# A change to a kernel

A Trainium2 kernel in raw Bass. Each change is traced through the code before it is run; then its result is given, and at the end why.

## The inputs

From the reference program:

~~~python
kernel_name = 'mk_gps_d2_gnn_r16_a26f34'
~~~

The reference program's inputs, by name, type and shape:

~~~text
x: float32 [3125, 256]
src: int32 [100000]
dst: int32 [100000]
edge_weight: float32 [100000]
L0_gnn_W_self: float32 [256, 256]
L0_gnn_W_neighbor: float32 [256, 256]
L0_gnn_bias: float32 [256]
L0_mix_W_qkv: float32 [256, 768]
L0_mix_b_qkv: float32 [768]
L0_mix_W_out: float32 [256, 256]
L0_mix_b_out: float32 [256]
L0_ffn_W1: float32 [256, 1024]
L0_ffn_b1: float32 [1024]
L0_ffn_Wg: float32 [1024, 8]
L0_ffn_bg: float32 [8]
L0_ffn_Wd: float32 [8, 1024, 256]
L0_ffn_bd: float32 [8, 256]
L1_gnn_weight: float32 [256, 256]
L1_gnn_bias: float32 [256]
L1_mix_Wq: float32 [256, 256]
L1_mix_bq: float32 [256]
L1_mix_Wk: float32 [256, 256]
L1_mix_bk: float32 [256]
L1_mix_Wv: float32 [256, 256]
L1_mix_bv: float32 [256]
L1_mix_Wo: float32 [256, 256]
L1_mix_bo: float32 [256]
L1_mix_W1: float32 [256, 1024]
L1_mix_b1: float32 [1024]
L1_mix_W2: float32 [1024, 256]
L1_mix_b2: float32 [256]
L1_mix_ln1_g: float32 [256]
L1_mix_ln1_b: float32 [256]
L1_mix_ln2_g: float32 [256]
L1_mix_ln2_b: float32 [256]
L1_ffn_Wg: float32 [256, 8]
L1_ffn_bg: float32 [8]
L1_ffn_W1: float32 [8, 256, 512]
L1_ffn_b1: float32 [8, 512]
L1_ffn_W2: float32 [8, 512, 256]
L1_ffn_b2: float32 [8, 256]
~~~

## The kernel

This version passes the check below. Parts that the changes do not touch are left out, as marked.

~~~python
import math
from contextlib import ExitStack
import concourse.bass as bass
from concourse import mybir
F32 = mybir.dt.float32
BF16 = mybir.dt.bfloat16
I32 = mybir.dt.int32
ALU = mybir.AluOpType
ACT = mybir.ActivationFunctionType
AX = mybir.AxisListType
N, E, D = 3125, 100000, 256
B = 125
NB = N // B
# ... lines 14 to 17 left out
CH = GS * GR
GL = 2
NTP = NT + CH + 1
MAXT = NT - CH + 1
H0, E0 = 1024, 8
# ... lines 23 to 28 left out
G = 5
NS = NB // G
HALVES = ((0, 3 * B), (3 * B, G * B))
# ... lines 32 to 38 stand in the diff
AP = 4
ALL = tuple(range(GR))
LO, HI = ALL[:GR // 2], ALL[GR // 2:]
MID = {"rows": ((0, LO),), "heads": ((0, HI),), "norm": ((1, LO),), "hidden": ((1, HI),),
# ... lines 43 to 45 left out
ds = bass.ds
def take(eng, sem, n=1):
    eng.wait_ge(sem, n)
    eng.sem_clear(sem)
class Chain:
    def __init__(self, eng, sem):
        self.eng, self.sem, self.n = eng, sem, 0
# ... lines 53 to 56 left out
    def restart(self):
        if self.n:
            self.eng.sem_clear(self.sem)
        self.n = 0
def program(nc, a, out):
    ctx = ExitStack()
    with ctx:
        def sb(name, shape, dt=F32):
            return ctx.enter_context(nc.sbuf_tensor(name, shape, dt))
        def sem(name):
            return ctx.enter_context(nc.semaphore(name))
        def pair(name):
            return [sem(name + "0"), sem(name + "1")]
        banks = [ctx.enter_context(nc.psum_tensor(f"bank{i}", [128, 512], F32)) for i in range(8)]
        ps_agg, ps_kv = banks[0], banks[7]
        ps_t, ps_h, ps_y = banks[1:3], banks[3:5], banks[5:7]
        ps_u = (banks[3], banks[4], banks[2], banks[7])
        feat0 = nc.dram_tensor("feat0", (N, D), F32).ap()
        feat1 = nc.dram_tensor("feat1", (N, D), F32).ap()
        rows_a = nc.dram_tensor("rows_a", (N, 2 * D), F32).ap()
        rows_b = nc.dram_tensor("rows_b", (N, 3 * D), F32).ap()
# ... lines 78 to 85 stand in the diff
        block_n = nc.dram_tensor("block_n", (NB, 1), I32).ap()
        ident = sb("ident", [128, 128])
        iota = sb("iota", [B, B])
        base = sb("base", [B, NB])
        base_col = sb("base_col", [NB, 1])
# ... lines 91 to 97 stand in the diff
        zero_r = sb("zero_r", [1, 512], BF16)
        dst_f = sb("dst_f", [B, NTP])
        w_f = sb("w_f", [B, NTP])
        src_i = sb("src_i", [B, NTP], I32)
        lo_tab = sb("lo_tab", [1, NB], I32)
# ... lines 103 to 107 left out
        idx_tail = sb("idx_tail", [B, 1], I32)
        dst_cur = sb("dst_cur", [B, CH])
        w_cur = sb("w_cur", [B, CH])
        dst_tail = sb("dst_tail", [B, 1])
        w_tail = sb("w_tail", [B, 1])
# ... lines 113 to 132 stand in the diff
        w_exp = [sb(f"w_exp{i}", [128, 2 * KC * H1]) for i in range(2)]
# ... lines 134 to 146 left out
        be = sb("be", [B, 2, D])
# ... lines 148 to 151 left out
        bias0 = bias_f[:, 0:4 * D]
# ... lines 153 to 174 stand in the diff
        y_big = xg[0:B, 0:NB, 0:D]
        msg = [cut(12800 + 1280 * j, 1280).rearrange("p (i n) -> p i n", i=G) for j in range(2)]
# ... lines 177 to 183 stand in the diff
        mv = sb("mv", [B, G, 2])
# ... lines 185 to 187 left out
        cum = cut(12700, G * E0).rearrange("p (i e) -> p i e", i=G)
# ... lines 189 to 192 left out
        def scratch(rows, at, n):
            return xg[0:rows, at:at + n, :].rearrange("p a b -> p (a b)")
        e_i32 = [scratch(TR, 4 * i, 4)[:, 0:TC * B].bitcast(I32) for i in range(2)]
        e_f32 = [scratch(TR, 8 + 4 * i, 4)[:, 0:TC * B] for i in range(3)]
        dig_lo, dig_hi = (cut(2560 + i * (NT // 2), NT // 2).bitcast(BF16) for i in range(2))
        oh_lo = [cut(2560 + NT + i * (DT * B // 2), DT * B // 2).bitcast(BF16)
# ... lines 199 to 205 stand in the diff
        l_x, l_edge, l_w0, l_wh, l_l1, l_c, l_bc, l_b1 = (
            sem(n) for n in ("x_loaded", "edges_loaded", "w_mix0_loaded", "w_hid0_loaded", "w_layer1_loaded",
                             "w_c_loaded", "biases_c_loaded", "b1_loaded"))
        const_full, edge_f_full, edge_ps_full, edge_ps_free = (
# ... lines 210 to 214 left out
        deg_full, deg_free, deg_ps_full = pair("degree_onehot_full"), pair("degree_onehot_free"), sem("degree_counted")
# ... lines 216 to 226 left out
        y_dve, y_free = pair("y_ps_full"), pair("y_ps_free")
# ... lines 228 to 237 left out
        y_stored = pair("results_landed")
# ... lines 239 to 241 left out
        rowa_full, rowa_free, rowa_in, rowa_used = (
# ... lines 243 to 259 stand in the diff
        loop_done = sem("projection_loop_done")
        dve_s, act_s = sem("vector_steps"), sem("scalar_steps")
        def rows(ap, s):
            return ap[ds(s * (G * B), G * B), :].rearrange("(i p) d -> p i d", p=B)
# ... lines 264 to 269 left out
        def by_part(ap):
            return ap.rearrange("(b p) d -> p b d", p=B)
# ... lines 272 to 281 left out
        @block.sync
# ... lines 283 to 289 stand in the diff
                sp.wait_ge((rowx_free, fout_free)[layer], 16)
                sp.wait_ge(scattered, 16 * (NB * (1, 3)[layer] + 1))
                for e in range(E0):
                    n = sp.value_load(pair_tab[0:1, e:e + 1], min_val=1, max_val=MAXP)
                    with sp.Fori(0, n) as t:
                        take(sp, xin_free)
                        sp.dma_start(x_in, pair_rows(sorted_in, e, t)).then_inc(xin_full, 16)
                take(sp, xin_free)
                sp.dma_start(x_in, pair_rows(sorted_in, 0, 0)).then_inc(xin_full, 16)
# ... lines 299 to 337 left out
            def x_rows(s):
                take(sp, xa_used)
                sp.dma_start(y, rows(feat0, s)).then_inc(xa_in, 16)
                sp.dma_start(x1, rows(a["x"], s)).then_inc(xa_in, 16)
# ... lines 342 to 357 stand in the diff
            with sp.Fori(0, NS) as s:
                take(sp, rowa_used)
                sp.dma_start(row_a, rows(rows_a, s)).then_inc(rowa_in, 16)
                take(sp, aggs_ready)
                sp.dma_start(agg_s[:, :, 0:D], rows(agg_rows0, s)).then_inc(rowa_in, 16)
# ... lines 363 to 373 stand in the diff
            sp.dma_start(w_h[:, :, :], wview(a["L1_mix_W1"])).then_inc(l_c, 16)
# ... lines 375 to 378 left out
            with sp.Fori(0, NS) as s:
                take(sp, q_full)
                sp.dma_start(rows(rows_b[:, 2 * D:3 * D], s), q1).then_inc(q_free, 16)
# ... lines 382 to 385 left out
            def nodes_in(s):
                take(sp, rowb_used)
                sp.dma_start(row_b, rows(rows_b, s)).then_inc(rowb_in, 16)
            def aggregates_in(s):
                take(sp, aggs_ready)
                take(sp, aggs_used)
# ... lines 392 to 398 stand in the diff
                nodes_in(p + 1)
                result_out(p)
# ... lines 401 to 423 stand in the diff
            chain(pool.memset(ident[:, :], 0.0))
# ... lines 425 to 431 stand in the diff
            chain(pool.affine_select(out=ident[:, :], in_=ident[:, :], compare_op=ALU.not_equal, fill=1.0,
                                     base=0, pattern=[[-1, 128]], channel_multiplier=1))
            pool.iota(iota[:, :], [[1, B]], base=0, channel_multiplier=0, allow_small_or_imprecise_dtypes=True)
            pool.iota(base[:, :], [[B, NB]], base=0, channel_multiplier=0, allow_small_or_imprecise_dtypes=True)
            chain(pool.iota(base_col[:, :], [[1, 1]], base=0, channel_multiplier=B, allow_small_or_imprecise_dtypes=True))
            pool.memset(dst_f[:, NT:], -1.0)
            pool.memset(w_f[:, NT:], 0.0)
# ... lines 439 to 445 stand in the diff
            take(pool, scratch_free)
            chain(pool.memset(xg[:, :, D:D + 1], 1.0))
            chain.restart()
            pool.wait_ge(feat0_stored, 80)
            pool.wait_ge(tables_loaded, 64)
            def indices(g):
                lo = pool.value_load(lo_tab[0:1, g % NB:g % NB + 1], min_val=0, max_val=NT - 1)
                pool.tensor_copy(idx_cur[g % 2][:, :], src_i[:, ds(lo, CH)]).then_inc(idx_full, 1)
            def gather(layer, b, feat):
# ... lines 455 to 457 left out
                for k in range(GR):
# ... lines 459 to 461 left out
                    for s in range(GS * k, GS * k + GS):
                        pool.indirect_dma_start(
                            xg[:, s, 0:D], None, feat,
                            bass.IndirectOffsetOnAxis(ap=idx_cur[g % 2][:, s:s + 1], axis=0)).then_inc(xg_full[s // GL], 16)
                with pool.Fori(0, n):
                    take(pool, tail_idx)
                    pool.indirect_dma_start(
                        xg[:, CH, 0:D], None, feat,
                        bass.IndirectOffsetOnAxis(ap=idx_tail[:, 0:1], axis=0)).then_inc(tail_full, 16)
            def expert_w(layer, e):
# ... lines 472 to 474 left out
                if layer == 0:
                    pool.dma_start(wd_sb[e % 2], a["L0_ffn_Wd"][e].rearrange("(j p) d -> p j d", p=128)).then_inc(full, 16)
                    pool.dma_start(be[:, e % 2, :], row(a["L0_ffn_bd"][e])).then_inc(full, 16)
                else:
                    pool.dma_start(w1e_sb[e % 2], wview(a["L1_ffn_W1"][e])).then_inc(full, 16)
                    pool.dma_start(w2e_sb[e % 2], a["L1_ffn_W2"][e].rearrange("(j p) d -> p j d", p=128)).then_inc(full, 16)
# ... lines 481 to 498 stand in the diff
                        expert_w(layer, e + 2)
            def scatter(n, src):
                take(pool, pos_full)
                for k in range(n):
                    for i in range(G):
                        pool.indirect_dma_start(
                            sorted_in, bass.IndirectOffsetOnAxis(ap=pos_cur[:, k, i:i + 1], axis=0),
                            src[:, i, :], None).then_inc(scattered, 16)
            def zero_tails(layer):
                take(pool, tails_known)
# ... lines 509 to 526 stand in the diff
            for e in range(2):
                expert_w(0, e)
# ... lines 529 to 546 stand in the diff
                gather(1, b, feat1)
                if b == NS:
# ... lines 549 to 563 stand in the diff
                return pe.matmul(o, w, r, start=first, stop=last, skip_group_check=not check)
            def zero(ps, cols, start, stop):
                return mm(ps[:, 0:cols], zero_w[:, :], zero_r[:, 0:cols], start, stop, False)
            def turn(ps, at, src, n=B):
                return pe.transpose(ps[:, at:at + n], src, ident[0:n, 0:n])
            def turn_rows(*srcs):
                for i in range(G):
                    take(pe, t_free[i % 2])
                    for n, src in enumerate(srcs):
                        for c in range(KC):
                            last = turn(ps_t[i % 2], B * (KC * n + c), src[:, i, 128 * c:128 * c + 128])
                    last.then_inc(t_act[i % 2], 1)
# ... lines 576 to 579 left out
            def at(k, i):
                return t4[:, k, B * i:B * i + B]
            pe.wait_ge(const_full, 1)
# ... lines 583 to 609 left out
            def aggregate(b, cols, layer, before, groups=ALL):
                landed = (b + layer * NB + 1) * (16 * GL)
                landed = landed if isinstance(landed, int) else pe.snap(landed)
                if groups[0] == 0:
                    take(pe, agg_free)
                for k in groups:
                    take(pe, oh_full[k])
                    for s in range(GS * k, GS * k + GS):
                        if s % GL == 0:
                            pe.wait_ge(xg_full[s // GL], landed)
# ... lines 620 to 623 left out
                if groups[-1] == GR - 1:
                    first = pe.value_load(cum_tab[0:1, ds(b, 1)], min_val=0, max_val=MAXT * NB)
                    n = pe.value_load(tail_n[0:1, ds(b, 1)], min_val=1, max_val=MAXT)
                    with pe.Fori(0, n) as c:
                        take(pe, tail_oh_full)
                        pe.wait_ge(tail_full, pe.snap((before + first + c + 1) * 16))
                        mm(ps_agg[0:B, 0:cols], oh[:, CH, :], xg[:, CH, 0:cols], False, False, False).then_inc(tail_free, 1)
# ... lines 631 to 653 left out
            def ranks():
# ... lines 655 to 659 left out
                mm(ps_t[0][0:B, E0 * G:E0 * G + E0], ones[0:B, :], cum[:, G - 1, :], True, True).then_inc(ps_full, 1)
            def experts(layer, w1, w2, n):
# ... lines 662 to 668 left out
                pe.wait_ge(routes_full, layer + 1)
# ... lines 670 to 672 left out
                for e in range(E0):
                    trips = pe.value_load(pair_tab[0:1, e:e + 1], min_val=1, max_val=MAXP)
                    pe.wait_ge(w_full[e % 2], loads(layer, e))
# ... lines 676 to 772 left out
            def project1(s):
                pe.wait_ge(nodes_full, s + 1)
# ... lines 775 to 839 left out
            def graph(b, plan):
# ... lines 841 to 843 left out
                for i in range(G):
                    turned(i)
                    take(pe, y_free[i % 2])
                    for c in range(KC):
                        last = mm(ps_y[i % 2][0:B, 0:D], at(c, i), wn[:, c, :], c == 0, c == 1)
# ... lines 849 to 855 stand in the diff
                beside("ranks", b, plan)
                ranks()
            with pe.Fori(0, NS - 1) as p:
# ... lines 859 to 864 left out
        def _(act):
# ... lines 866 to 891 left out
            def keep_aggregate(b, ap):
# ... lines 893 to 897 left out
                act.dma_start(ap[ds(b * B, B), :], agg_t[:, 0:cols]).then_inc(aggt_free, 16)
                chain.restart()
# ... lines 900 to 903 left out
# ... lines 904 to 914 stand in the diff
                for e in range(E0):
                    trips = act.value_load(pair_tab[0:1, e:e + 1], min_val=1, max_val=MAXP)
                    with act.Fori(0, trips):
# ... lines 918 to 925 left out
            with act.Fori(0, NS) as s:
# ... lines 927 to 937 left out
                act.activation(st[:, 3, :], st[:, 2, :], ACT.Sqrt).then_inc(act_out, 1)
# ... lines 939 to 946 left out
            def layer0(s, more):
# ... lines 948 to 959 left out
# ... lines 960 to 965 stand in the diff
# ... lines 966 to 969 left out
            with act.Fori(0, NS - 1) as s:
                layer0(s, AB)
# ... lines 972 to 979 stand in the diff
# ... lines 980 to 1013 left out
        def _(dve):
            chain = Chain(dve, dve_s)
            ts, tt, stt = dve.tensor_scalar, dve.tensor_tensor, dve.scalar_tensor_tensor
# ... lines 1017 to 1036 left out
            def norm(dst, src, g=None, beta=None):
                norm_sums(src)
                norm_rows(dst, src, g, beta)
# ... lines 1040 to 1049 left out
            dve.wait_ge(const_full, 1)
# ... lines 1051 to 1156 left out
            def tails(b, weighted):
# ... lines 1158 to 1160 left out
                with dve.Fori(0, n) as c:
                    at = nc.s_assert_within(dve.snap(lo + c + CH), 0, NTP - 1,
                                            skip_runtime_bounds_check_because="a block's last tile lies inside the table")
                    take(dve, tail_free)
                    dve.tensor_copy(idx_tail[:, :], src_i[:, ds(at, 1)]).then_inc(tail_idx, 1)
# ... lines 1166 to 1168 left out
                    if weighted:
                        ts(oh[:, CH, :], iota[:, :], dst_tail[:, 0:1], w_tail[:, 0:1],
                           ALU.is_equal, ALU.mult).then_inc(tail_oh_full, 1)
                    else:
                        ts(oh[:, CH, :], iota[:, :], dst_tail[:, 0:1], None, ALU.is_equal).then_inc(tail_oh_full, 1)
# ... lines 1174 to 1187 left out
            def attend0(s, more):
                take(dve, xa_in, 32)
                dve.sem_inc(v_full, 1)
                for i in range(G):
# ... lines 1192 to 1198 left out
                    if i < G - 1:
                        last.then_inc(y_free[i % 2], 1)
                chain(last)
                dve.sem_inc(y_free[0], 1)
# ... lines 1203 to 1245 left out
            dve.sem_inc(y_free[0], 1)
# ... lines 1247 to 1249 left out
            dve.sem_inc(y_free[1], 1)
# ... lines 1251 to 1272 left out
            def positions(s, masks):
                take(dve, ps_full)
                pr = ps_t[0][0:B, 0:E0 * G].rearrange("p (i e) -> p i e", i=G)
                chain(tt(lg[:, :, :], pr, cnt[:, :].unsqueeze(1).to_broadcast([B, G, E0]), ALU.add))
                chain(tt(cnt[:, :], cnt[:, :], ps_t[0][0:B, E0 * G:E0 * G + E0], ALU.add))
                dve.sem_inc(t_free[0], 1)
                for k, mask in enumerate(masks):
# ... lines 1280 to 1293 stand in the diff
                         pair_at[:, :].unsqueeze(1).to_broadcast([B, E0, MAXP]), ALU.is_ge))
                chain(dve.tensor_reduce(pairs_f[:, :], pair_msk[:, :, :], AX.X, ALU.add))
                chain(ts(pairs_f[:, :], pairs_f[:, :], 1.0, None, ALU.max))
                chain(dve.tensor_copy(pair_tab[:, :], pairs_f[0:1, :]))
                chain(dve.memset(before_f[:, :], 0.0))
                chain(dve.tensor_tensor_scan(before_f[:, 1:E0 + 1], ones[0:B, 0:E0], pairs_f[:, :], 0.0,
                                             ALU.mult, ALU.add))
# ... lines 1301 to 1315 stand in the diff
                    dve.wait_ge(w_full[e % 2], loads(layer, e))
# ... lines 1317 to 1335 stand in the diff
                        onehots(s * AB + AA * NS + i, True)
# ... lines 1337 to 1347 left out
                each(lambda i: tt(x1[:, i, :], ps_y[i % 2][0:B, 0:D], row_a[:, i, 0:D], ALU.add), y_dve, y_free)
                dve.sem_inc(rowx_full, 1)
                if not isinstance(s, int) or s < NS - 1:
                    dve.sem_inc(rowa_used, 1)
                hots(1)
# ... lines 1353 to 1359 stand in the diff
                degs(2)
# ... lines 1361 to 1363 left out
                chain(tt(lg[:, :, :], pg, bg_bc[:, :].unsqueeze(1).to_broadcast([B, G, 8]), ALU.add))
# ... lines 1365 to 1384 left out
                chain.restart()
            def nodes1(s):
# ... lines 1387 to 1404 stand in the diff
                dve.memset(v1[:, :, :, 128:129], 1.0)
                for i in range(G):
                    take(dve, h_dve[i % 2])
                    tt(row_a[:, i, :], ps_h[i % 2][0:B, :], bias1[:, 0:512], ALU.add).then_inc(h_free[i % 2], 1)
                    take(dve, y_dve[i % 2])
                    last = tt(v1[:, i, :, 0:128], ps_y[i % 2][0:B, 0:D].rearrange("p (c n) -> p c n", c=2),
                              bias1[:, 2 * D:3 * D].rearrange("p (c n) -> p c n", c=2), ALU.add)
                    if i < G - 1:
# ... lines 1413 to 1418 stand in the diff
                take(dve, act_out2[1])
                chain(stt(out=ek[:, :, D:2 * D], in0=row_a[:, :, D:2 * D], scalar=0.0, in1=ek[:, :, D:2 * D],
# ... lines 1421 to 1435 left out
            take(dve, deg_ps_full)
# ... lines 1437 to 1453 stand in the diff
            dve.sem_inc(loop_done, 1)
            dve.sem_inc(rowb_used, 1)
            dve.sem_inc(fout_free, 16)
# ... lines 1457 to 1462 left out
            chain(last)
# ... lines 1464 to 1471 stand in the diff
                for j, groups in plan.get(stage, ()):
# ... lines 1473 to 1507 left out
            def graph(s, b, plan):
# ... lines 1509 to 1514 left out
                for i in range(G):
                    last = ts(agg_s[:, i, 0:D], agg_s[:, i, 0:D], rs[:, i:i + 1], None, ALU.mult)
                chain(last)
                dve.sem_inc(v_full, 1)
                for j, groups in plan.get("aggs", ()):
# ... lines 1520 to 1527 stand in the diff
                chain(stt(out=row_a[:, :, 0:D], in0=row_a[:, :, 0:D], scalar=0.0, in1=row_a[:, :, D:2 * D],
                          op0=ALU.max, op1=ALU.add))
# ... lines 1530 to 1536 stand in the diff
                pg = ps_t[0][0:B, 0:8 * G].rearrange("p (i e) -> p i e", i=G)
                chain(tt(lg[:, :, :], pg, bg_bc[:, :].unsqueeze(1).to_broadcast([B, G, 8]), ALU.add))
# ... lines 1539 to 1549 left out
            with dve.Fori(0, NS - 1) as p:
                mixer(p * AP + NQ, MID)
                graph(p, p * AP + NQ, MID)
# ... lines 1553 to 1582 stand in the diff
L1_mix_b1 L1_mix_W2 L1_mix_b2 L1_mix_ln1_g L1_mix_ln1_b L1_mix_ln2_g L1_mix_ln2_b L1_ffn_Wg L1_ffn_bg
# ... lines 1584 to 1598 left out
~~~

## The check

Each version is built for the chip and then run in the instruction-level simulator with its race detector on. The run must end, and the outputs must be finite and agree with the reference within bounds. A version can fail by a data race, a semaphore race, a deadlock, NaN or inf, wrong values, a read of memory that it has not written, or a refusal by the build. The simulator fills memory that was never written with NaN and refuses most reads of bytes that still belong to an earlier tile. The race detector takes semaphore waits and drains, with what follows from them, as order. Queue order serves between TensorE's matmuls and transposes, except in the row-tile case below; on another engine it does not order a compute instruction's write after an earlier compute instruction's read, whatever the distance. It also counts as data races, when nothing orders them, two engines on one PSUM bank and 32-partition quadrant, reads included; two matmuls from different row tiles of one tiling mode into one bank and quadrant; and two Pool instructions in which different Q7 cores both read or both write the same 16 partitions, the cores being counted from each operand's start partition. A wait on an engine's compute instruction covers its earlier compute instructions. Most reads of SBUF or PSUM bytes last written under another tensor's name are refused, padding included.

## Change 1, to the kernel above

~~~diff
--- before.py
+++ after.py
@@ -32,7 +32,6 @@
 PT = 2 * B
 MAXP = -(-N // PT)
 CAP = N + PT
-ALLP = 2 * N // PT + E0
 DT = 20
 TAIL = G * B + PT
 AA, AB = 1, 5
@@ -78,8 +77,8 @@
         agg_rows0 = nc.dram_tensor("agg_rows0", (N, D), F32).ap()
         agg_rows1 = nc.dram_tensor("agg_rows1", (N, D + 1), F32).ap()
         rows_x = nc.dram_tensor("rows_x", (N, D), F32).ap()
-        sorted_in = nc.dram_tensor("sorted_in", (E0 * CAP, D), F32).ap()
-        sorted_out = nc.dram_tensor("sorted_out", (ALLP * PT, D), F32).ap()
+        sorted_in = nc.dram_tensor("sorted_in", (E0 * CAP, D + 1), F32).ap()
+        expert_rows = nc.dram_tensor("expert_rows", (N, D), F32).ap()
         tile_min = nc.dram_tensor("tile_min", (TR, TC), F32).ap()
         tile_max = nc.dram_tensor("tile_max", (TR, TC), F32).ap()
         block_lo = nc.dram_tensor("block_lo", (NB, 1), I32).ap()
@@ -91,7 +90,8 @@
         ones = sb("ones", [128, B])
         below = sb("below", [B, B])
         next_col = sb("next_col", [B, 1])
-        zeros = sb("zeros", [B, D])
+        pad_rows = sb("pad_rows", [B, D + 1])
+        id_tab = sb("id_tab", [B, NB])
         region = sb("region", [B, E0])
         pair_at = sb("pair_at", [B, MAXP])
         zero_w = sb("zero_w", [1, 128], BF16)
@@ -113,20 +113,15 @@
         xg = sb("xg", [B, CH + 1, D + 1])
         oh = sb("oh", [B, CH + 1, B])
         inv_out = sb("inv_out", [B, NB])
-        pos_f = sb("pos_f", [B, 2, NB])
-        pos_up = sb("pos_up", [B, 2, NB])
-        pos_out = sb("pos_out", [B, 2, NB])
-        pos_tab = sb("pos_tab", [B, 2, NB], I32)
         pos_cur = sb("pos_cur", [B, 2, G], I32)
-        pos_get = [sb(f"pos_get{j}", [B, 2, G], I32) for j in range(2)]
         p_tab = sb("p_tab", [B, NB])
-        p_cur = sb("p_cur", [B, G])
+        ids_next = sb("ids_next", [B, 2])
+        ids_cur = sb("ids_cur", [B, 2], I32)
         cnt = sb("cnt", [B, E0])
         count = sb("count", [B, E0])
         pair_msk = sb("pair_msk", [B, E0, MAXP])
         pairs_f = sb("pairs_f", [B, E0])
         before_f = sb("before_f", [B, E0 + 1])
-        shift = sb("shift", [B, E0])
         before_tab = sb("before_tab", [1, E0], I32)
         tail_tab = sb("tail_tab", [1, E0], I32)
         pair_tab = sb("pair_tab", [1, E0], I32)
@@ -153,22 +148,22 @@
         bias1 = bias_f[:, 4 * D:7 * D]
         bc = bias
         bg_bc = sb("bg_bc", [B, E0])
-        arena = sb("arena", [128, 19020])
+        arena = sb("arena", [128, 19085])
         def cut(at, n, parts=B):
             return arena[0:parts, at:at + n]
         row_a = cut(0, 2560).rearrange("p (i n) -> p i n", i=G)
         row_b = cut(2560, 3840).rearrange("p (i n) -> p i n", i=G)
-        x1, y, f_out = (cut(n, 1280).rearrange("p (i n) -> p i n", i=G) for n in (6400, 7680, 8960))
-        x_in = cut(8960, PT // B * D).rearrange("p (i n) -> p i n", i=2)
-        y_out = cut(8960 + PT // B * D, PT // B * D).rearrange("p (i n) -> p i n", i=2)
+        x1, f_out = (cut(n, 1280).rearrange("p (i n) -> p i n", i=G) for n in (6400, 8965))
+        y_ids, r_ids = (cut(n, G * (D + 1)).rearrange("p (i n) -> p i n", i=G) for n in (7680, 17800))
+        y, r_out = y_ids[:, :, 0:D], r_ids[:, :, 0:D]
+        x_in = cut(8965, PT // B * (D + 1)).rearrange("p (i n) -> p i n", i=2)
+        y_out = cut(9479, PT // B * D).rearrange("p (i n) -> p i n", i=2)
         t4 = sb("t4", [128, 2500])[:, :].rearrange("p (k n) -> p k n", k=4)
         ht = cut(12800, 5000, 128).rearrange("p (j n) -> p j n", j=8)
         ek = cut(12800, 2560).rearrange("p (i n) -> p i n", i=G)
         v1 = cut(15360, G * 258).rearrange("p (i c n) -> p i c n", i=G, c=2)
         t4f = cut(12800, 512, 128)
         bv_rows = cut(13312, 250, 128).rearrange("p (c n) -> p c n", c=2)
-        sums = [(x1, y, row_a[:, :, 0:D], f_out),
-                tuple(xg[0:B, G * k:G * k + G, 0:D] for k in range(4))]
         x_big = cut(0, 6400).rearrange("p (b d) -> p b d", b=NB)
         h_big = x_big
         n_big = cut(6400, 6400).rearrange("p (b d) -> p b d", b=NB)
@@ -177,7 +172,7 @@
         q1 = cut(2560, 1280).rearrange("p (i n) -> p i n", i=G)
         agg_t = sb("agg_t", [B, D + 1])
         b_tmp = agg_t[:, 0:D]
-        agg_s = cut(10240, G * (D + 1)).rearrange("p (i n) -> p i n", i=G)
+        agg_s = cut(10245, G * (D + 1)).rearrange("p (i n) -> p i n", i=G)
         kvf = cut(17800, 512, 128)
         st = sb("st", [B, 12, G])
         bn6 = sb("bn6", [B, G, 6])
@@ -199,7 +194,7 @@
                  .rearrange("p (l t) -> p l t", t=DT) for i in range(2)]
         oh_hi = [cut(18360 + i * (DT * NB // 2), DT * NB // 2).bitcast(BF16)
                  .rearrange("p (l t) -> p l t", t=DT) for i in range(2)]
-        iota_t = cut(8960, DT * B // 2).bitcast(BF16).rearrange("p (l t) -> p l t", t=DT)
+        iota_t = cut(8965, DT * B // 2).bitcast(BF16).rearrange("p (l t) -> p l t", t=DT)
         src_lo, src_hi = cut(2560 + NT, NT), cut(2560 + 2 * NT, NT)
         range_t = scratch(NB, 0, 16)
         t_min, t_max, t_msk, t_val, t_iot = (range_t[:, NT * i:NT * i + NT] for i in range(5))
@@ -243,17 +238,15 @@
             sem(n) for n in ("row_a_full", "row_a_stored", "row_a_loaded", "row_a_used"))
         rowb_in, rowb_used = sem("row_b_loaded"), sem("row_b_used")
         q_full, q_free, phi_full = sem("queries1_full"), sem("queries1_stored"), sem("phi_full")
-        rowx_full, rowx_free, rowx_in, rowx_used = (
-            sem(n) for n in ("resid_full", "resid_stored", "resid_loaded", "resid_used"))
+        rowx_full, rowx_free, rowx_in = sem("resid_full"), sem("resid_stored"), sem("resid_loaded")
         pos_full, scattered = sem("positions_made"), sem("rows_scattered")
-        got, got_used, sum_in = pair("results_gathered"), pair("results_used"), pair("sum_rows_loaded")
-        sum_full, sum_free = pair("sum_full"), pair("sum_stored")
-        routes_full, tails_known, tails_stored, sorted_done, out_filled = (
-            sem(n) for n in ("routes_made", "tails_known", "tails_stored", "results_stored", "results_filled"))
-        xin_full, xin_free, yout_full, yout_free = (
-            sem(n) for n in ("sorted_rows_loaded", "sorted_rows_used", "results_full", "results_out"))
+        routes_full, tails_known, tails_stored, sorted_done = (
+            sem(n) for n in ("routes_made", "tails_known", "tails_stored", "results_stored"))
+        xin_full, xin_free, yout_free = (
+            sem(n) for n in ("sorted_rows_loaded", "sorted_rows_used", "results_out"))
+        yout_full, ids_full, ids_free = pair("results_full"), sem("next_ids_full"), sem("next_ids_free")
         fout_full, fout_free = sem("f_out_full"), sem("f_out_stored")
-        nodes_full, nodes_stored = sem("nodes1_full"), sem("nodes1_stored")
+        nodes_full, nodes_stored, head_stored = sem("nodes1_full"), sem("nodes1_stored"), sem("nodes1_head_stored")
         msg_full, msg_stored = sem("messages1_full"), pair("messages1_stored")
         step_got = [sem(f"step_results_gathered{s}") for s in range(NS)]
         aggs_used = sem("step_aggs_used")
@@ -283,7 +276,7 @@
         def _(sp):
             for s in (rowa_free, rowx_free, aggt_free, q_free):
                 sp.sem_inc(s, 16)
-            for s in (xin_free, yout_free):
+            for s in (xin_free, yout_free, ids_free):
                 sp.sem_inc(s, 1)
             def sorted_rows(layer):
                 sp.wait_ge(routes_full, layer + 1)
@@ -342,16 +335,10 @@
             def keep_rows_a(s):
                 take(sp, rowa_full)
                 sp.dma_start(rows(rows_a, s), row_a).then_inc(rowa_free, 16)
-            ov = sorted_out.rearrange("(g i p) d -> g p i d", p=B, i=6)
-            def fill_results(g):
-                sp.dma_start(ov[g], zeros[:, :].unsqueeze(1).to_broadcast([B, 6, D])).then_inc(out_filled, 16)
-            sp.wait_ge(const_full, 1)
             x_rows(0)
-            for s in range(NS - 1):
+            with sp.Fori(0, NS - 1) as s:
                 x_rows(s + 1)
                 keep_rows_a(s)
-                for g in range(3 * s, min(3 * s + 3, ALLP // 3)):
-                    fill_results(g)
             keep_rows_a(NS - 1)
             take(sp, loop_done)
             sp.dma_start(b1_col[:, :], a["L0_ffn_b1"].rearrange("(j p) -> p j", p=128)).then_inc(l_b1, 16)
@@ -363,11 +350,15 @@
                 take(sp, rowx_full)
                 sp.dma_start(rows(rows_x, s), x1).then_inc(rowx_free, 16)
             sorted_rows(0)
+            take(sp, sorted_done)
             for s in range(NS):
+                sp.dma_start(y_big[:, G * s:G * s + G, :], rows(expert_rows, s)).then_inc(step_got[s], 16)
+            for s in range(NS):
+                sp.wait_ge(nodes_full, s + 1)
+                sp.dma_start(rows(rows_b[:, 0:D], s), h_big[:, G * s:G * s + G, :]).then_inc(
+                    head_stored if s < 3 else nodes_stored, 16)
                 sp.wait_ge(msg_full, s + 1)
                 sp.dma_start(rows(feat1, s), msg[s % 2]).then_inc(msg_stored[s % 2], 16)
-            sp.wait_ge(nodes_full, NS)
-            sp.dma_start(by_part(rows_b[:, 0:D]), h_big).then_inc(nodes_stored, 16)
             sp.dma_start(by_part(rows_b[:, D:2 * D]), n_big).then_inc(nodes_stored, 16)
             sp.dma_start(wn[:, :, :], wview(a["L1_gnn_weight"])).then_inc(l_c, 16)
             sp.dma_start(wo[:, :, :], wview(a["L1_mix_Wo"])).then_inc(l_c, 16)
@@ -392,7 +383,7 @@
                 sp.dma_start(agg_s[:, :, :], rows(agg_rows1, s)).then_inc(aggs_in, 16)
             def result_out(s):
                 take(sp, fout_full)
-                sp.dma_start(rows(rows_x, s), f_out).then_inc(fout_free, 16)
+                sp.dma_start(rows(out, s), f_out).then_inc(fout_free, 16)
             nodes_in(0)
             with sp.Fori(0, NS - 1) as p:
                 aggregates_in(p)
@@ -401,23 +392,6 @@
             aggregates_in(NS - 1)
             result_out(NS - 1)
             sorted_rows(1)
-            def sum_step(s, j):
-                if not (isinstance(s, int) and s < 2):
-                    take(sp, sum_full[j])
-                    sp.dma_start(rows(out, s - 2), sums[j][3]).then_inc(sum_free[j], 16)
-                sp.dma_start(sums[j][0], rows(rows_x, s)).then_inc(sum_in[j], 16)
-            take(sp, rowx_used)
-            for j in range(2):
-                sum_step(j, j)
-            with sp.Fori(1, NS // 2) as p:
-                for j in range(2):
-                    sum_step(p * 2 + j, j)
-            sum_step(NS - 1, 0)
-            for j, s in ((1, NS - 2), (0, NS - 1)):
-                take(sp, sum_full[j])
-                sp.dma_start(rows(out, s), sums[j][3]).then_inc(sum_free[j], 16)
-            for j in range(2):
-                sp.wait_ge(sum_free[j], 16)
         @block.gpsimd
         def _(pool):
             chain = Chain(pool, pool_s)
@@ -425,7 +399,9 @@
             pool.memset(zero_w[:, :], 0.0)
             pool.memset(zero_r[:, :], 0.0)
             pool.memset(ones[:, :], 1.0)
-            pool.memset(zeros[:, :], 0.0)
+            pool.memset(pad_rows[:, 0:D], 0.0)
+            pool.memset(pad_rows[:, D:], float(N))
+            pool.iota(id_tab[:, :], [[B, NB]], base=0, channel_multiplier=1, allow_small_or_imprecise_dtypes=True)
             pool.iota(next_col[:, :], [[1, 1]], base=1, channel_multiplier=1, allow_small_or_imprecise_dtypes=True)
             pool.iota(region[:, :], [[CAP, E0]], base=0, channel_multiplier=0, allow_small_or_imprecise_dtypes=True)
             pool.iota(pair_at[:, :], [[PT, MAXP]], base=0, channel_multiplier=0, allow_small_or_imprecise_dtypes=True)
@@ -439,7 +415,7 @@
             chain(pool.memset(src_i[:, NT:], 0))
             chain.restart()
             pool.sem_inc(const_full, 1)
-            pool.dma_start(sorted_in[0:1, :], zeros[0:1, :]).then_inc(scattered, 16)
+            pool.dma_start(sorted_in[0:1, :], pad_rows[0:1, :]).then_inc(scattered, 16)
             take(pool, scratch_free)
             pool.iota(t_iot, [[1, NT]], base=0, channel_multiplier=0,
                       allow_small_or_imprecise_dtypes=True).then_inc(tile_iota, 1)
@@ -481,18 +457,23 @@
                     pool.dma_start(be[:, e % 2, :], row(a["L1_ffn_b2"][e])).then_inc(full, 16)
             def results_out(layer, e):
                 trips = pool.value_load(pair_tab[0:1, e:e + 1], min_val=1, max_val=MAXP)
-                first = pool.value_load(before_tab[0:1, e:e + 1], min_val=e, max_val=ALLP - E0 + e)
+                first = pool.value_load(before_tab[0:1, e:e + 1], min_val=e, max_val=2 * N // PT + e)
                 with pool.Fori(0, trips) as t:
-                    take(pool, yout_full)
-                    pair = nc.s_assert_within(pool.snap(first + t), 0, ALLP - 1,
-                                              skip_runtime_bounds_check_because="ALLP pairs hold all rows")
-                    pool.dma_start(sorted_out[ds(pair * PT, PT), :].rearrange("(i p) d -> p i d", p=B),
-                                   y_out).then_inc(y_stored[layer], 16)
-                    pool.wait_ge(y_stored[layer], pool.snap((first + t + 1) * 16))
+                    for i in range(2):
+                        take(pool, yout_full[i])
+                        rows_of = bass.IndirectOffsetOnAxis(ap=ids_cur[:, i:i + 1], axis=0)
+                        if layer == 0:
+                            pool.indirect_dma_start(expert_rows, rows_of, y_out[:, i, :], None, bounds_check=N - 1,
+                                                    oob_is_err=False).then_inc(y_stored[layer], 16)
+                        else:
+                            pool.indirect_dma_start(out, rows_of, y_out[:, i, :], None, bounds_check=N - 1,
+                                                    oob_is_err=False, compute_op=ALU.add).then_inc(y_stored[layer], 16)
+                    pool.wait_ge(y_stored[layer], pool.snap((first + t + 1) * 32))
                     pool.sem_inc(yout_free, 1)
             def expert_results(layer):
                 pool.wait_ge(routes_full, layer + 1)
-                pool.wait_ge(out_filled, 16 * (ALLP // 3))
+                if layer == 1:
+                    pool.wait_ge(fout_free, 16)
                 for e in range(E0):
                     results_out(layer, e)
                     if e + 2 < E0:
@@ -509,18 +490,8 @@
                 for e in range(E0):
                     tail = pool.value_load(tail_tab[0:1, e:e + 1], min_val=CAP * e, max_val=CAP * e + N - G * B)
                     pool.dma_start(sorted_in[ds(tail, TAIL), :].rearrange("(i p) d -> p i d", p=B),
-                                   zeros[:, :].unsqueeze(1).to_broadcast([B, TAIL // B, D])).then_inc(tails_stored, 16)
+                                   pad_rows[:, :].unsqueeze(1).to_broadcast([B, TAIL // B, D + 1])).then_inc(tails_stored, 16)
                 pool.wait_ge(tails_stored, 16 * E0 * (layer + 1))
-            def collect(s, j, dsts):
-                take(pool, got_used[j])
-                n = len(dsts)
-                chain(pool.tensor_copy(pos_get[j][:, 0:n, :], pos_tab[:, 0:n, ds(s * G, G)]))
-                chain.restart()
-                for k, dst in enumerate(dsts):
-                    for i in range(G):
-                        pool.indirect_dma_start(
-                            dst[:, i, :], None, sorted_out,
-                            bass.IndirectOffsetOnAxis(ap=pos_get[j][:, k, i:i + 1], axis=0)).then_inc(got[j], 16)
             indices(0)
             for b in range(AA * NS):
                 gather(0, b, feat0)
@@ -529,18 +500,13 @@
             for b in range(AA * NS, NB):
                 gather(0, b, feat0)
                 if b >= AA * NS + AB and (b - AA * NS) % AB == 0:
-                    scatter(1, y)
-            scatter(1, y)
+                    scatter(1, y_ids)
+            scatter(1, y_ids)
             zero_tails(0)
-            scatter(1, y)
+            scatter(1, y_ids)
             pool.wait_ge(rowx_free, 16)
             pool.dma_start(h_big, by_part(rows_x)).then_inc(rowx_in, 16)
             expert_results(0)
-            take(pool, sorted_done)
-            for i in range(NB):
-                pool.indirect_dma_start(
-                    y_big[:, i, :], None, sorted_out,
-                    bass.IndirectOffsetOnAxis(ap=pos_tab[:, 0, i:i + 1], axis=0)).then_inc(step_got[i // G], 16)
             for j in range(2):
                 pool.wait_ge(msg_stored[j], 16 * ((NS + 1 - j) // 2))
             for b in range(NB):
@@ -549,15 +515,10 @@
                     for e in range(2):
                         expert_w(1, e)
                 if b > NQ + AP and (b - NQ - 1) % AP == 0:
-                    scatter(2, row_a[:, :, D:2 * D])
+                    scatter(2, r_ids)
             zero_tails(1)
-            scatter(2, row_a[:, :, D:2 * D])
+            scatter(2, r_ids)
             expert_results(1)
-            take(pool, sorted_done)
-            with pool.Fori(0, NS // 2) as p:
-                for j in range(2):
-                    collect(p * 2 + j, j, sums[j][1:3])
-            collect(NS - 1, 0, sums[0][1:3])
         @block.tensor
         def _(pe):
             def mm(o, w, r, first, last, check=True):
@@ -849,7 +810,7 @@
                     last.then_inc(y_dve[i % 2], 1)
                 beside("elu", b, plan)
                 take(pe, v_full)
-                turn_rows(row_a[:, :, D:2 * D])
+                turn_rows(r_out)
                 for i in range(G):
                     turned(i)
                 gates(lambda j, i: at(j, i), KC)
@@ -904,11 +865,14 @@
             def experts(layer, n, b):
                 def copy_pair():
                     take(act, t_act[0])
-                    act.sem_inc(xin_free, 1)
                     chain(act.activation(t4[:, 0:KC, 0:PT], ps_t[0][:, 0:KC * PT].rearrange("p (k n) -> p k n", k=KC),
                                          ACT.Copy))
                     act.sem_inc(t_free[0], 1)
                     act.sem_inc(t_full, 1)
+                    take(act, ids_free)
+                    chain(act.activation(ids_next[:, :], x_in[:, :, D], ACT.Copy))
+                    act.sem_inc(ids_full, 1)
+                    act.sem_inc(xin_free, 1)
                 act.wait_ge(routes_full, layer + 1)
                 copy_pair()
                 chain.restart()
@@ -960,6 +924,16 @@
                 if more:
                     agg(4)
                     step_ready()
+            def messages(s):
+                act.wait_ge(nodes_full, s + 1)
+                if s >= 2:
+                    act.wait_ge(msg_stored[s % 2], 16 * (s // 2))
+                for i in range(G):
+                    b = G * s + i
+                    last = act.activation(msg[s % 2][:, i, :], n_big[:, b, :], ACT.Copy, scale=inv_out[:, b:b + 1])
+                chain(last)
+                act.sem_inc(msg_full, 1)
+                chain.restart()
             def project1(s):
                 copy_turned(2)
                 for n in (1, 0):
@@ -972,8 +946,9 @@
             layer0(NS - 1, 0)
             root(inv_out[:, :])
             experts(0, J0, lambda e, j: b1_col[:, j:j + 1])
-            with act.Fori(0, NS):
+            for s in range(NS):
                 root(sd[:, :])
+                messages(s)
             with act.Fori(0, NS) as s:
                 project1(s)
             keep_aggregate(NS, agg_rows1)
@@ -1280,14 +1255,12 @@
                     chain(tt(mask, mask, lg[:, :, :], ALU.mult))
                     chain(dve.tensor_reduce(st[:, 4 + k, :], mask, AX.X, ALU.add))
                     chain(dve.tensor_copy(pos_cur[:, k, :], st[:, 4 + k, :]))
-                n = len(masks)
-                chain(dve.tensor_copy(pos_f[:, 0:n, ds(s * G, G)], st[:, 4:4 + n, :]))
                 dve.sem_inc(pos_full, 1)
             def ends():
                 chain(dve.tensor_copy(tail_tab[:, :], cnt[0:1, :]))
                 dve.sem_inc(tails_known, 1)
                 chain.restart()
-            def routes(n):
+            def routes():
                 chain(tt(count[:, :], cnt[:, :], region[:, :], ALU.subtract))
                 chain(ts(count[:, :], count[:, :], -1.0, None, ALU.add))
                 chain(tt(pair_msk[:, :, :], count[:, :].unsqueeze(2).to_broadcast([B, E0, MAXP]),
@@ -1301,15 +1274,6 @@
                 chain(dve.tensor_copy(before_tab[:, :], before_f[0:1, 0:E0]))
                 chain(dve.tensor_copy(cnt[:, :], region[:, :]))
                 dve.sem_inc(routes_full, 1)
-                chain(ts(shift[:, 1:E0], pairs_f[:, 0:E0 - 1], float(PT), -float(CAP), ALU.mult, ALU.add))
-                for e in range(1, E0):
-                    chain(ts(pos_up[:, 0:n, :], pos_f[:, 0:n, :], region[:, e:e + 1], None, ALU.is_ge))
-                    chain(ts(pos_up[:, 0:n, :], pos_up[:, 0:n, :], shift[:, e:e + 1], None, ALU.mult))
-                    if e == 1:
-                        chain(tt(pos_out[:, 0:n, :], pos_f[:, 0:n, :], pos_up[:, 0:n, :], ALU.add))
-                    else:
-                        chain(tt(pos_out[:, 0:n, :], pos_out[:, 0:n, :], pos_up[:, 0:n, :], ALU.add))
-                chain(dve.tensor_copy(pos_tab[:, 0:n, :], pos_out[:, 0:n, :]))
             def experts(layer):
                 for e in range(E0):
                     trips = dve.value_load(pair_tab[0:1, e:e + 1], min_val=1, max_val=MAXP)
@@ -1317,19 +1281,22 @@
                     chain.restart()
                     with dve.Fori(0, trips):
                         take(dve, yout_free)
+                        take(dve, ids_full)
+                        chain(dve.tensor_copy(ids_cur[:, :], ids_next[:, :]))
+                        dve.sem_inc(ids_free, 1)
                         for i in range(2):
                             take(dve, y_dve[i])
-                            last = tt(y_out[:, i, :], ps_y[i][0:B, 0:D], be[:, e % 2, :], ALU.add)
-                            if i == 0:
-                                last.then_inc(y_free[0], 1)
-                        chain(last)
-                        dve.sem_inc(y_free[1], 1)
-                        dve.sem_inc(yout_full, 1)
+                            chain(tt(y_out[:, i, :], ps_y[i][0:B, 0:D], be[:, e % 2, :], ALU.add))
+                            dve.sem_inc(y_free[i], 1)
+                            dve.sem_inc(yout_full[i], 1)
                         chain.restart()
                     dve.sem_inc(w_free[e % 2], 1)
-                take(dve, yout_free)
-                dve.sem_inc(yout_free, 1)
-                dve.sem_inc(sorted_done, 1)
+                take(dve, ids_full)
+                dve.sem_inc(ids_free, 1)
+                if layer == 0:
+                    take(dve, yout_free)
+                    dve.sem_inc(yout_free, 1)
+                    dve.sem_inc(sorted_done, 1)
             def layer0(s, more, last=False):
                 def hots(i):
                     if 0 < i < more or i == more and more and not last:
@@ -1353,7 +1320,7 @@
                 degs(1)
                 landed = s * (16 * G) + 16
                 dve.wait_ge(scattered, landed if isinstance(s, int) else dve.snap(landed))
-                dve.tensor_copy(p_cur[:, 0:1], ones[0:B, 0:1])
+                dve.tensor_copy(y_ids[:, :, D], id_tab[:, ds(s * G, G)])
                 norm(y, x1)
                 dve.sem_inc(v_full, 1)
                 hots(2)
@@ -1387,18 +1354,13 @@
                 at = slice(G * s, G * s + G)
                 h, n = h_big[:, at, :], n_big[:, at, :]
                 dve.wait_ge(rowx_in, 16)
-                dve.wait_ge(step_got[s], 16 * G)
+                dve.wait_ge(step_got[s], 16)
                 for i in range(G):
                     last = stt(out=h[:, i, :], in0=y_big[:, G * s + i, :], scalar=p_tab[:, G * s + i:G * s + i + 1],
                                in1=h[:, i, :], op0=ALU.mult, op1=ALU.add)
                 chain(last)
                 norm(n, h)
                 dve.sem_inc(nodes_full, 1)
-                if s >= 2:
-                    dve.wait_ge(msg_stored[s % 2], 16 * (s // 2))
-                iv = inv_out[:, at].unsqueeze(2).to_broadcast([B, G, D])
-                chain(tt(msg[s % 2], n, iv, ALU.mult))
-                dve.sem_inc(msg_full, 1)
                 chain.restart()
             def project1(s):
                 take(dve, k4_used)
@@ -1413,6 +1375,8 @@
                         last.then_inc(y_free[i % 2], 1)
                 chain(last)
                 dve.sem_inc(y_free[0], 1)
+                for j in range(2):
+                    dve.wait_ge(msg_stored[j], 16 * ((NS + 1 - j) // 2))
                 for n in (1, 0):
                     chain(ts(ek[:, :, D * n:D * n + D], row_a[:, :, D * n:D * n + D], 0.0, None, ALU.min))
                     dve.sem_inc(act_in2[n], 1)
@@ -1437,17 +1401,16 @@
             chain(ts(inv_out[:, :], ps_kv[0:B, 0:NB], 1.0, None, ALU.max))
             root()
             chain(dve.reciprocal(inv_out[:, :], inv_out[:, :]))
-            routes(1)
+            routes()
             onehots(0, False)
             experts(0)
             dve.sem_inc(k4_used, 1)
             for s in range(NS):
                 nodes1(s)
-            dve.wait_ge(nodes_stored, 32)
-            for j in range(2):
-                dve.wait_ge(msg_stored[j], 16 * ((NS + 1 - j) // 2))
+            dve.wait_ge(head_stored, 48)
             with dve.Fori(0, NS) as s:
                 project1(s)
+            dve.wait_ge(nodes_stored, 48)
             take(dve, k4_used)
             take(dve, q_free, 16)
             take(dve, sums_full)
@@ -1464,8 +1427,6 @@
             chain.restart()
             tails(NS, False)
             onehots(NQ, False)
-            chain(dve.tensor_copy(p_cur[:, 0:1], ones[0:B, 0:1]))
-            chain.restart()
             dve.wait_ge(l_c, 16 * 7)
             dve.wait_ge(l_bc, 16 * 7)
             def beside(stage, b, plan):
@@ -1520,8 +1481,6 @@
                     onehots(b + j + 1, False, groups)
                 each(lambda i: tt(row_a[:, i, 0:D], ps_y[i % 2][0:B, 0:D], bc[:, 0, :], ALU.add), y_dve, y_free)
                 dve.sem_inc(aggs_used, 1)
-                landed = s * (32 * G) + 16 * (NB + 1)
-                dve.wait_ge(scattered, landed if isinstance(s, int) else dve.snap(landed))
                 chain(ts(row_a[:, :, D:2 * D], row_a[:, :, 0:D], 0.0, None, ALU.min))
                 dve.sem_inc(act_in, 1)
                 take(dve, act_out)
@@ -1530,7 +1489,10 @@
                 take(dve, fout_free, 16)
                 chain(stt(out=f_out, in0=row_a[:, :, 0:D], scalar=-1.0, in1=x1, op0=ALU.add, op1=ALU.add))
                 dve.sem_inc(fout_full, 1)
-                norm(row_a[:, :, D:2 * D], f_out)
+                landed = s * (32 * G) + 16 * (NB + 1)
+                dve.wait_ge(scattered, landed if isinstance(s, int) else dve.snap(landed))
+                dve.tensor_copy(r_ids[:, :, D], id_tab[:, ds(s * G, G)])
+                norm(r_out, f_out)
                 dve.sem_inc(v_full, 1)
                 beside("elu", b, plan)
                 take(dve, ps_full)
@@ -1553,30 +1515,8 @@
             ends()
             mixer(NB - NL, LAST)
             graph(NS - 1, NB - NL, LAST)
-            routes(2)
+            routes()
             experts(1)
-            dve.sem_inc(rowx_used, 1)
-            for j in range(2):
-                dve.sem_inc(got_used[j], 1)
-            def sum_step(p, j, first, last):
-                resid, one, two, o = sums[j]
-                take(dve, sum_in[j], 16)
-                if not first:
-                    take(dve, sum_free[j], 16)
-                landed = (p + 1) * (32 * G)
-                dve.wait_ge(got[j], landed if isinstance(p, int) else dve.snap(landed))
-                chain(tt(o, resid, one, ALU.add))
-                chain(tt(o, o, two, ALU.add))
-                dve.sem_inc(sum_full[j], 1)
-                if not last:
-                    dve.sem_inc(got_used[j], 1)
-                chain.restart()
-            for j in range(2):
-                sum_step(0, j, True, False)
-            with dve.Fori(1, NS // 2) as p:
-                for j in range(2):
-                    sum_step(p, j, False, False)
-            sum_step(NS // 2, 0, False, True)
 _NAMES = """x src dst edge_weight L0_gnn_W_self L0_gnn_W_neighbor L0_gnn_bias L0_mix_W_qkv L0_mix_b_qkv
 L0_mix_W_out L0_mix_b_out L0_ffn_W1 L0_ffn_b1 L0_ffn_Wg L0_ffn_bg L0_ffn_Wd L0_ffn_bd L1_gnn_weight
 L1_gnn_bias L1_mix_Wq L1_mix_bq L1_mix_Wk L1_mix_bk L1_mix_Wv L1_mix_bv L1_mix_Wo L1_mix_bo L1_mix_W1
~~~

### Trace

1. The diff in order.
- `ALLP` goes.
- `sorted_in` becomes D+1 = 257 wide. `sorted_out` becomes `expert_rows` (N, D).
- `zeros` becomes `pad_rows` [B,257], and `id_tab` is new.
- The arena grows by 65 words. `y_ids`, `r_ids`, `x_in`, `y_out`, `f_out`, `agg_s` and `iota_t` are laid out anew.
- Semaphores: `got`, `got_used`, `sum_*`, `out_filled` and `rowx_used` go; the `yout_full` pair, `ids_full`, `ids_free` and `head_stored` come.
- SP: a Fori in place of the filling loop, loads of `expert_rows`, `h_big` stored per step, `f_out` sent straight to `out`, the summing removed.
- Pool: indirect stores with bounds, adding in layer 1.
- PE: transposes `r_out`. ACT: copies ids, makes messages.
- DVE: id columns, the new experts handshake, moved waits.

2. Space and layout. Removed words per partition: 256 + 150 (pos_f, pos_up, pos_out) + 50 + 20 + 5 + 8 = 489. Added: 257 + 25 + 2 + 2 + 65 = 351. The total shrinks. Arena: `y_ids` 7680–8965, `x_in` 8965–9479, `y_out` 9479–9991, `f_out` 8965–10245, `agg_s` 10245–11530, `iota_t` 8965–10215, `r_ids` 17800–19085. Starts are whole fp32 words, and the end equals the new arena size.

3. Does `r_ids` destroy live data? `ht` ends at 17800, so it is clear. `kvf` = `cut(17800, 512, 128)` shares 17800–18312. Its readers and writers are in left-out lines, so whether it is live during layer 1's `graph` cannot be settled from the printed text. This stays an open risk, not a demonstrated fault.

4. Id values. `id_tab` holds p + 125·b. `rows(ap, s)` puts node 625s + 125i + p at partition p, slot i, and `id_tab[:, ds(s*G, G)]` is column 5s + i: the same number. Last: 124 + 125·24 = 3124. fp32 holds these exactly. The unchained copy to `y_ids[:, :, D]` precedes `norm`, whose chained waits cover it before `pos_full`.

5. Padding. Could a pair read an unwritten row? `zero_tails` writes 875 rows from the count before the last step, which adds at most 625, so 250 spare rows remain, one whole pair. They carry 3125.0, above N−1 = 3124, so `oob_is_err=False` drops them. The upper end is CAP·e + 2500 + 875 = CAP·e + 3375, exactly the region. Every loaded row is written.

6. The ids handshake. `ids_free` starts at 1. ACT's first `copy_pair` takes it, copies `x_in[:, :, D]` after `t_act[0]`, and raises `ids_full` and then `xin_free`; so SP cannot refill `x_in` before both PE and ACT have read. DVE trip 0 takes `yout_free` and `ids_full`, converts to `ids_cur`, and raises `ids_free`. A middle trip t: ACT's copy for t+1 needs DVE's copy for t, which needs Pool's trip t−1, which needs y of t−1. No arrow points back. The extra load at the end gives one more `ids_full`, which DVE takes after its loop, restoring `ids_free` to 1 for layer 1. For 20 pairs: 21 copies, 21 takes.

7. May `ids_cur` or `y_out` be overwritten while Pool's DMAs read them? Pool takes `yout_full[0]` and `[1]`, issues two DMAs, and waits `(first + t + 1) * 32`: 32 at the first pair, 64 next, always all issued so far. Only then comes `yout_free`, which DVE takes before writing. `take` clears each `yout_full[i]` before its next possible increment. Two DMAs sharing the counter are safe because the wait asks for their full sum.

8. Adding into `out`. The Trainium skill's DMA page says duplicate indices in one accumulating scatter lose additions, and that accumulates on the same bytes need a semaphore wait. One expert holds a node at most once, so the 250 live ids of a pair are distinct; duplicate pads are dropped. A node's second expert comes in another trip, after the `y_stored` wait. The base value: `result_out` fills all five steps of `out`, each earlier `fout_free` is taken by DVE, and Pool waits `routes_full` 2 and then `fout_free` 16. By then DVE has cleared the earlier 16, so only the last store can satisfy it. The accumulate is issued from GpSimd, as that page requires.

9. Layer 0's return path. DVE raises `sorted_done` after taking the last `yout_free`, so `expert_rows` has landed before SP loads it. Each top-1 node is written once, so all 3125 rows exist. `step_got[s]` receives one DMA, 16, matching the wait. Pool's layer-1 gathers into `xg` wait for `msg_stored` 48 and 32, which follow every `nodes1` read of `y_big`.

10. `messages(s)` reads `n_big` after `nodes_full` ≥ s+1. For s = 2 it waits `msg_stored[0]` ≥ 16, for s = 4 ≥ 32, before rewriting a slot. SP stores h and then waits `msg_full`; ACT does not depend on that h store. DVE's norm of s+1 needs ACT's `root`, which follows `messages(s)`. No cycle.

11. Reuse after the split stores. `project1` writes `row_a` 0–2560 and `q1` 2560–3840: steps 0 to 2 of `h_big`, covered by `head_stored` 48. `ek` at 12800 overlies `msg`, and both `msg_stored` waits stand before its first write; `v1` starts at 15360, past `msg`. The rest of `h_big` and `n_big` is covered by `nodes_stored` 48 (two h stores, one n store) after the loop.

12. The moved `scattered` wait in `graph`: 160s + 416 guards `r_ids` and, later, `pos_cur`. It stands before both writes; `row_a` is no longer a scatter source. `x_rows` writes only columns 0–256 exclusive of `y_ids`, in the earlier phase.

13. Weighing: counts, trips, indices and orders close. The riskiest new access is the accumulating scatter into `out`; `pool.wait_ge(y_stored[layer], pool.snap((first + t + 1) * 32))` with the `fout_free` wait closes it. The overlap of `r_ids` with `kvf` is a point unseen lines could turn into wrong values. The printed lines favour a pass.

Verdict before the run: it passes the check (chance of passing: 66 in 100).

### Result

The version failed with a data race.

~~~text
RaceCondition: Single-core race (core 0)
WRITE(dst_cur) without proper synchronization with prior op READ(dst_cur) which is DVE instruction #2079, but this WRITE is only synchronized with DVE instructions through #2078.
Prior Instruction I-19084 : DVE TensorScalarPtr out=[dt.float32@oh_set:[[4125, 125], [1, 125]]] in=[dt.float32@iota_set:[[125, 125], [1, 125]], dt.float32@dst_cur_set:[[32, 125], [1, 1]]] op0=AluOpType.is_equal reverse0=False op1=AluOpType.bypass reverse1=False apply_transpose=False is_tensor_scalar_addr=False is_scalar_tensor_tensor=False is_tensor_tensor_scan=False negate_second_output=False 
Current Instruction I-19151 : DVE TensorScalarPtr out=[dt.float32@dst_cur_set:[[32, 125], [1, 32]]] in=[dt.float32@dst_f_set:R[DVE_tmp_19154][[833, 125], [1, 32]], dt.float32@base_set:R[DVE_tmp_19156][[25, 125], [1, 1]]] op0=AluOpType.subtract reverse0=False op1=AluOpType.bypass reverse1=False apply_transpose=False is_tensor_scalar_addr=False is_scalar_tensor_tensor=False is_tensor_tensor_scan=False negate_second_output=False  update:S[vector_steps]++1
~~~

## Trying a fix

The message sets a one-hot build that reads `dst_cur`, DVE instruction #2079, against a later `subtract` into `dst_cur`, ordered only through #2078. Both are on DVE, whose queue order does not put a write after an earlier read. The write's register offsets place it in a block taken from a loop: likely the first `onehots(b + j + 1, False, groups)` of `beside` after `onehots(NQ, False)`. Between them the change removed `chain(dve.tensor_copy(p_cur[:, 0:1], ones[0:B, 0:1]))` and its restart. As data that copy was dead; its wait covered the last one-hot. The waits on `l_c` and `l_bc` cover loads only. A repair needs a chained DVE instruction there. `before_f` serves: `routes` clears it again before its next printed use. Other printed removals leave chained work nearby.

~~~diff
--- before.py
+++ after.py
@@ -1428,4 +1428,6 @@
             tails(NS, False)
             onehots(NQ, False)
+            chain(dve.memset(before_f[:, :], 0.0))
+            chain.restart()
             dve.wait_ge(l_c, 16 * 7)
             dve.wait_ge(l_bc, 16 * 7)
~~~

The memset follows the last one-hot in DVE's queue, and the wait on it covers that read before any later write of `dst_cur`. The restart leaves the chain as the passing kernel left it. `before_f` was last read by the chained copy to `before_tab`, so the memset adds no printed hazard and no space. The remaining risk is a second fault further on: `r_ids` over `kvf`, or the accumulating stores into `out`. A pass is more likely than not. Chance of passing: 76 in 100.

The patched version passed the check.

The run confirms that a chained step after `onehots(NQ, False)` removes the race and that no second fault shows in the simulator; the patched version was not run on a chip. The patch cures the fault: its wait is real order, though the zeros written to `before_f` are not needed there. The place of the later write, marked as likely, rests on left-out lines, and the part of `Chain` that waits is left out too. The try's sentence that a repair needs a chained DVE instruction is too strong: the check also takes a drain as order, so a drain between the one-hots and the later write would be another repair.

## Why change 1 failed

The check decides: off TensorE, queue order does not place a compute instruction's write after an earlier compute instruction's read, whatever the distance, while a wait on an engine's compute instruction covers its earlier compute instructions. Before the change, the wait behind the `p_cur` copy protected these lines.

Chip: the Trainium skill's VectorE page measures data hazards between VectorE instructions for read after write, and the simulator runs do not settle whether this write after read does harm on a chip.

The trace in hindsight. No step visited the deletion of the `p_cur` copy and its `chain.restart()` in DVE's main body. Step 1 listed `p_cur` as a removed name, and step 2 counted its 5 words as freed space; neither asked what the copy's semaphore step ordered. The printed lines gave the warning: it was the only chained instruction printed in DVE's main body between `onehots(NQ, False)` and the layer-1 block loop, with two waits on loads left there. Step 13's claim that the orders close was therefore false.

Step 3's doubt about `kvf` is not borne out: the patched version keeps that layout and passes the check.

To carry over. When a chained instruction is deleted on any engine but TensorE, find which earlier reads its wait had covered, and see that a wait that covers the read, or a drain, still stands between each of them and the next write of the same buffer, since this checker gives no queue order there.
